# A change to a kernel

A Trainium2 kernel in raw Bass. Each change is traced through the code before it is run; then its result is given, and at the end why.

## The inputs

From the reference program:

~~~python
kernel_name = 'mk_xattn_ffn_d2_seqx_r4_8f49d8'
~~~

The reference program's inputs, by name, type and shape:

~~~text
x: float32 [8, 256, 256]
ctx_768: float32 [8, 256, 192]
mask_BxS_bf1: bool [8, 256]
mask_BxS2_bf1: bool [8, 256]
L0_xattn_Wq: float32 [256, 128]
L0_xattn_Wk: float32 [192, 128]
L0_xattn_Wv: float32 [192, 256]
L0_xattn_W_film_in: float32 [256, 512]
L0_xattn_b_film_in: float32 [512]
L0_xattn_W_film_out: float32 [256, 512]
L0_xattn_b_film_out: float32 [512]
L0_xattn_g_norm_in: float32 [256]
L0_xattn_b_norm_in: float32 [256]
L0_xattn_g_norm_out: float32 [256]
L0_xattn_b_norm_out: float32 [256]
L0_xattn_g_ffn: float32 [256]
L0_xattn_b_ffn: float32 [256]
L0_xattn_W1: float32 [256, 1024]
L0_xattn_b1: float32 [1024]
L0_xattn_W2: float32 [1024, 256]
L0_xattn_b2: float32 [256]
L0_xattn_log_dt: float32 [256]
L0_xattn_A_re: float32 [256, 64]
L0_xattn_A_im: float32 [256, 64]
L0_xattn_C_re: float32 [256, 64]
L0_xattn_C_im: float32 [256, 64]
L0_xattn_D_skip: float32 [256]
L0_xattn_mod_gate: float32 []
L0_ffn_q_nw: float32 [255, 256]
L0_ffn_q_nb: float32 [255]
L0_ffn_q_w1: float32 [256, 256, 16]
L0_ffn_q_b1: float32 [256, 16]
L0_ffn_q_w2: float32 [256, 16, 256]
L0_ffn_q_b2: float32 [256, 256]
L0_ffn_k_nw: float32 [255, 256]
L0_ffn_k_nb: float32 [255]
L0_ffn_k_w1: float32 [256, 256, 16]
L0_ffn_k_b1: float32 [256, 16]
L0_ffn_k_w2: float32 [256, 16, 256]
L0_ffn_k_b2: float32 [256, 256]
L0_ffn_v_nw: float32 [255, 256]
L0_ffn_v_nb: float32 [255]
L0_ffn_v_w1: float32 [256, 256, 16]
L0_ffn_v_b1: float32 [256, 16]
L0_ffn_v_w2: float32 [256, 16, 256]
L0_ffn_v_b2: float32 [256, 256]
L0_ffn_f_nw: float32 [255, 256]
L0_ffn_f_nb: float32 [255]
L0_ffn_f_w1: float32 [256, 256, 16]
L0_ffn_f_b1: float32 [256, 16]
L0_ffn_f_w2: float32 [256, 16, 256]
L0_ffn_f_b2: float32 [256, 256]
L1_xattn_wq: float32 [256, 256]
L1_xattn_bq: float32 [256]
L1_xattn_wk: float32 [192, 256]
L1_xattn_bk: float32 [256]
L1_xattn_wv: float32 [192, 256]
L1_xattn_bv: float32 [256]
L1_xattn_wo: float32 [256, 256]
L1_xattn_bo: float32 [256]
L1_ffn_router_w: float32 [256, 8]
L1_ffn_router_bias: float32 []
L1_ffn_gate_w: float32 [8, 256, 128]
L1_ffn_up_w: float32 [8, 256, 128]
L1_ffn_down_w: float32 [8, 128, 256]
L1_ffn_s_gate_w: float32 [256, 512]
L1_ffn_s_up_w: float32 [256, 512]
L1_ffn_s_down_w: float32 [512, 256]
~~~

## The kernel

This version passes the check below. Parts that the changes do not touch are left out, as marked.

~~~python
from contextlib import ExitStack
import numpy as np
import concourse.bass as bass
from concourse import mybir
ALU = mybir.AluOpType
ACT = mybir.ActivationFunctionType
AX_X = mybir.AxisListType.X
F32 = mybir.dt.float32
BF16 = mybir.dt.bfloat16
I32 = mybir.dt.int32
U8 = mybir.dt.uint8
P = 128
B = 8
S = 256
D = 256
DCTX = 192
CP = DCTX // 2
ST = S // P
DC = D // P
NT = B * ST
# ... lines 21 to 28 left out
NN, NL, LW, DEPTH = 255, 256, 16, 8
# ... lines 30 to 56 left out
def wait_apart(eng, handle, value):
    eng.to_reg(value)
    eng.wait_ge(handle, 1)
    eng.wait_ge(handle, value)
def in_turns(eng, step, count=B):
# ... lines 62 to 74 left out
    def mark(self, ins):
        self.n += 1
        ins.then_inc(self.s, 1)
        return self.n
    def wait(self, n=None):
# ... lines 80 to 83 left out
    def wait_apart(self):
        wait_apart(self.eng, self.s, self.base + self.n)
    def end(self):
        assert self.n == self.per, f"the turn has {self.n} steps"
class Core:
    def __init__(self, nc, ctx, dram):
        self.nc, self.ctx, self.dram, self.own = nc, ctx, dram, []
# ... lines 91 to 96 left out
        self.loads = [self.sem("x_loaded"), self.sem("ctx_loaded")]
        self.setup = self.sem("constants_set")
# ... lines 99 to 102 left out
    def sb(self, ctx, name, shape, dt=F32, side="left"):
        return ctx.enter_context(self.nc.sbuf_tensor(name, shape, dt, side=side))
    def shared(self, ctx, name, *parts):
        sizes = [[int(np.prod(shape)) for shape in part] for part in parts]
        whole = self.sb(ctx, name, [P, max(sum(n) for n in sizes)])
        views = []
        for part, n in zip(parts, sizes):
            at = 0
            for shape, k in zip(part, n):
                v = whole[:, at:at + k]
                if len(shape) == 2:
                    v = v.rearrange("p (a b) -> p a b", a=shape[0])
                if len(shape) == 3:
                    v = v.rearrange("p (a b c) -> p a b c", a=shape[0], b=shape[1])
                views.append(v)
                at += k
        return views
    def ps(self, ctx, name, shape, dt=F32):
        return ctx.enter_context(self.nc.psum_tensor(name, shape, dt))
    def sem(self, name):
        handle = self.nc.alloc_semaphore(name=name)
        self.own.append(handle)
        return handle
    def lasting_sem(self, name):
        return self.nc.alloc_semaphore(name=name)
    def phase(self, stage, *args, **kwargs):
        self.own = []
        stage(self, *args, **kwargs)
        self.nc.clear_and_free_semaphores(self.own)
        self.nc.all_engine_barrier()
    def flag(self, name, per=1):
        return Signal(self.sem(name), per)
# ... lines 135 to 145 left out
        def sb(name, shape, dt=F32):
            return core.sb(ctx, "a_" + name, shape, dt)
# ... lines 148 to 194 left out
def first_stage(core, ctx, kr, ki, weights, leaves, tokens):
    nc, dram = core.nc, core.dram
    R = H0 * ST
    HALF = R // 2
    HD = D // 2
    with ExitStack() as own:
        def sb(name, shape, dt=F32):
            return core.sb(own, name, shape, dt)
        def shared(name, *parts):
            return core.shared(own, name, *parts)
# ... lines 205 to 222 left out
        part = [part0, part1]
# ... lines 224 to 236 left out
        st, mv = sb("a_stats", [P, 2, ST, 6]), sb("a_mean_var", [P, 2, ST, 2])
# ... lines 238 to 240 left out
        xnT, qk, score = sb("a_xnT", [P, DC, S]), sb("a_qk", [P, 2, S]), sb("a_score", [P, R, S])
# ... lines 242 to 246 left out
        log_in, fields, kdft_in, x_first = (core.sem("s4_" + n) for n in (
            "log_dt_in", "fields_in", "kernel_dft_in", "x_first_in"))
        chain, tables_built, picked = (core.sem("s4_" + n) for n in ("steps", "leaf_tables", "picks"))
        asked, given, g_blank, khalf = (core.sem("s4_" + n) for n in (
            "act_asked", "act_given", "G_blank", "K_half"))
        tables, kdone, kevac, fdone, spectrum_in = (core.sem("s4_" + n) for n in (
            "tables", "k", "k_evac", "f", "spectrum_in"))
        film_set = core.sem("a_film_set")
        sig = core.flag
        masks, bias_cast, bias_rest = (core.sem("a_" + n) for n in ("masks", "bias_cast",
# ... lines 257 to 273 left out
        dn_ps, dn_sb = sig("a_down_ps"), sig("a_down")
        o_var, o_rs, o_sb, done = sig("a_o_var"), sig("a_o_rstd"), sig("a_o"), sig("a_done")
# ... lines 276 to 282 stand in the diff
            return (ksb[NA * q:NA * (q + 1)].rearrange("a (h d) c -> a h d c", h=2)[:, :, d],
                    pk[:, d, :, 2 * q:2 * q + 2].rearrange("a d h c -> a h d c"))
        with nc.Block() as block:
            @block.sync
            def _(sp):
# ... lines 288 to 304 left out
            def _(pool):
                do = Chain(pool, core.sem("a_pool_steps"))
# ... lines 307 to 334 left out
                def root(n, var, rs, i):
# ... lines 336 to 338 left out
                    pool.tensor_scalar(off[:, n, :], off[:, n, :], -1.0, None, ALU.mult
                                       ).then_inc(rs.s, 1)
# ... lines 341 to 366 left out
                def step(i):
# ... lines 368 to 371 left out
                    if has(z):
# ... lines 373 to 378 left out
                        do(pool.tensor_tensor(out[:], out[:], g_out[:].unsqueeze(1)
                                              .to_broadcast(wide), ALU.mult))
# ... lines 381 to 387 stand in the diff
                        pool.tensor_tensor(f_out[:, :, D:2 * D], f_out[:, :, D:2 * D],
# ... lines 389 to 431 left out
            def _(act):
# ... lines 433 to 467 left out
                def projected(f):
                    reached(act, xT_ps, f)
                    act.activation(xnT[:], pA[:], ACT.Copy).then_inc(xT_sb.s, 1)
# ... lines 471 to 581 left out
            def _(dve):
                do = Chain(dve, chain)
                def stats(buffer, mean_var, tiles, src, signal):
# ... lines 585 to 632 left out
                def step(i):
# ... lines 634 to 645 left out
                    if has(z):
# ... lines 647 to 651 left out
                        stats(st[:, 1], mv[:, 1], range(ST), lambda t: xr[:, t, :], o_var)
# ... lines 653 to 655 left out
                    if has(m):
# ... lines 657 to 664 left out
                        do.wait()
                        dve.tensor_tensor(x1[:], x1[:], pW[:, 0:2, 1, :], ALU.add
# ... lines 667 to 673 stand in the diff
                            eight(b, r)
                            take(r, range(R))
# ... lines 676 to 814 left out
            def _(pe):
# ... lines 816 to 825 left out
                def values(f, g):
                    at = f * S + g * P
# ... lines 828 to 876 left out
                def step(i):
# ... lines 878 to 984 left out
                    if has(m):
# ... lines 986 to 990 left out
                        for t in range(ST):
                            for part in range(2):
                                for k in range(2):
                                    last = pe.matmul(pA[:, t, :],
# ... lines 995 to 997 left out
                                                     stop=(part == 1 and k == 1))
# ... lines 999 to 1004 left out
                for i in STEPS:
                    step(i)
def standard_factors(core, pool, do, out, hold, var):
    do(rstd_of(pool, do, out, var, core.minus_half[:]))
    do(pool.tensor_tensor(hold, var, out, ALU.mult))
    do.mark(pool.tensor_tensor(hold, hold, out, ALU.mult))
    do.wait_apart()
    do(pool.tensor_scalar(hold, hold, D / (D - 1), None, ALU.mult))
    do.mark(pool.tensor_tensor(hold, hold, core.plus_half[:], ALU.pow))
# ... lines 1014 to 1019 stand in the diff
        self.factor = core.sb(ctx, "token_factor", [P, NT])
class Norms:
    def __init__(self, core, ctx, name, kinds, tiles=ST):
        self.core, self.kinds, self.tiles = core, kinds, tiles
        self.st = core.sb(ctx, name + "_stats", [P, tiles, 6])
        self.mv = core.sb(ctx, name + "_mean_var", [P, kinds, tiles, 2])
        self.rstd = core.sb(ctx, name + "_rstd", [P, kinds, tiles])
        self.half = core.sb(ctx, name + "_minus_half", [P, tiles])
        self.var = core.flag(name + "_var", kinds)
        self.rs = core.flag(name + "_rs", kinds)
    def stats(self, dve, do, n, src):
        for t in range(self.tiles):
            do.mark(dve.bn_stats(self.st[:, t, :], src(t)))
        do.wait_apart()
        for t in range(self.tiles):
            last = dve.bn_aggr(self.mv[:, n, t, :], self.st[:, t, :])
        last.then_inc(self.var.s, 1)
    def root(self, pool, do, i, n):
        reached_apart(pool, self.var, i, n + 1)
        rstd_of(pool, do, self.rstd[:, n, :], self.mv[:, n, :, 1], self.half[:]
                ).then_inc(self.rs.s, 1)
    def normal(self, dve, i, n, dst, src):
        reached(dve, self.var, i, n + 1)
        reached(dve, self.rs, i, n + 1)
        for t in range(self.tiles):
            last = dve.tensor_scalar(dst[:, t, :], src(t), self.mv[:, n, t, 0:1],
                                     self.rstd[:, n, t:t + 1], ALU.subtract, ALU.mult)
        return last
GROUP = 8
NG8 = NL // GROUP
PAIRS8 = NG8 // 2
UNITS = NT + NG8 - 1
# ... lines 1052 to 1055 left out
TOKEN = D + 1
XW = D + 4
# ... lines 1058 to 1064 stand in the diff
    def __init__(self, core, ctx):
        self.path = core.sb(ctx, "leaf_path", [P, 2, NL], BF16)
        self.table = core.sb(ctx, "leaf_table", [P, 2, NG8 + 1], BF16)
        self.tri = core.sb(ctx, "earlier_rows", [P, P], BF16)
        self.unit_leaf = core.sb(ctx, "unit_leaf", [P, NG8])
        self.group_no = core.sb(ctx, "group_no", [P, NG8])
# ... lines 1071 to 1074 left out
        self.ints = core.sb(ctx, "leaf_ints", [P, 2 + 4 + NT + 2 * NG8], I32)
        self.power = core.sb(ctx, "word_powers", [P, WORDS], I32)
        self.bit = core.sb(ctx, "word_bits", [P, WORDS])
    def build(self, pool, do):
        do(pool.memset(self.path[:], 0.0))
        for level in range(DEPTH):
            nodes = 1 << level
            for c in range(1 if level < DEPTH - 1 else 2):
                for half, sign in enumerate((-1.0, 1.0)):
                    here = self.path[:, c, :].rearrange("p (a h i) -> p a h i", a=nodes, h=2)
                    here = here[:, :, half, :]
# ... lines 1086 to 1090 left out
        for h in range(2):
            here = self.table[:, h, 0:NG8]
# ... lines 1093 to 1098 left out
        do(pool.affine_select(out=self.tri[:], in_=self.tri[:], compare_op=ALU.is_gt, fill=0.0,
                              base=0, pattern=[[1, P]], channel_multiplier=-1))
# ... lines 1101 to 1103 left out
        here = self.bit[:]
        do(pool.memset(here, 1.0))
        do(pool.affine_select(out=here, in_=here, compare_op=ALU.is_ge, fill=0.0, base=0,
                              pattern=[[-WORD, WORDS]], channel_multiplier=1))
        do(pool.affine_select(out=here, in_=here, compare_op=ALU.is_ge, fill=0.0, base=WORD - 1,
                              pattern=[[WORD, WORDS]], channel_multiplier=-1))
# ... lines 1110 to 1131 left out
class GroupWeights:
# ... lines 1133 to 1141 left out
    def load_pair(self, sp, f, pair):
        at = (f * PAIRS8 + pair) * P
# ... lines 1144 to 1149 left out
    def load_biases(self, sp):
        for f in range(4):
            at = f * PAIRS8 * P
            rows = self.rows[at:at + PAIRS8 * P, DC * GH:DC * GH + 2]
            sp.dma_start(self.b1[:, f, :].rearrange("p (g c) -> p g c", c=2),
                         rows.rearrange("(g p) c -> p g c", p=P)).then_inc(self.b1_in, 16)
class Places:
    def __init__(self, core, ctx, nf):
        self.groups = core.sb(ctx, f"groups{nf}", [P, nf, NT, NG8], BF16)
        self.earlier = core.sb(ctx, f"earlier_groups{nf}", [P, nf, NT + 1, NG8], BF16)
class Routing:
    NF = 3
    ITEMS = B + 2 * B
    def __init__(self, core, ctx, tokens, leaves, places, rows, leaf_i, nw, xnT, banks):
        self.core, self.tokens, self.leaves = core, tokens, leaves
        self.places, self.rows, self.leaf_i, self.nw, self.xnT = places, rows, leaf_i, nw, xnT
# ... lines 1166 to 1172 stand in the diff
        self.psT = psX[0][:].rearrange("p (c s) -> p c s", c=DC)
        self.psG = psX[1][:, 0:ST * (NG8 + 1)].rearrange("p (t g) -> p t g", t=ST)
        self.psL, self.psS = ([b[:].rearrange("p (c s) -> p c s", c=2) for b in part]
                              for part in (psL, psS))
        self.loaded = [core.sem(f"r_loaded{f}") for f in range(self.NF)]
        (self.ready, self.var, self.rs, self.norm, self.T_ps, self.T_sb, self.L_ps, self.side_sb,
         self.S_ps, self.leaf_sb, self.G_ps, self.G_sb, self.routed, self.leaves_known) = (
            core.sem("r_" + n) for n in ("ready", "var", "factor_out", "norm", "T_ps", "T_sb", "L_ps",
                                         "side_sb", "S_ps", "leaf_sb", "G_ps", "G_sb", "routed",
# ... lines 1182 to 1188 stand in the diff
            sp.dma_start(self.nw[:, n, :, :], dram[f"L0_ffn_{f}_nwT"]
                         .rearrange("(c p) n -> p c n", p=P)).then_inc(self.loaded[n], 16)
            nbs = dram[f"L0_ffn_{f}_nb"].rearrange("(n a) -> n a", a=1)
            sp.dma_start(self.nb[:, n, 0:1], nbs[0:P]).then_inc(self.loaded[n], 16)
# ... lines 1193 to 1202 stand in the diff
    def act_find(self, act, n):
        act.wait_ge(self.S_ps, n + 1)
# ... lines 1205 to 1208 left out
    def act(self, act):
        for i in range(self.ITEMS + 1):
            if i < B:
                self.act_turned(act, i)
# ... lines 1213 to 1234 stand in the diff
                                     ALU.subtract, ALU.mult)
        last.then_inc(self.norm, 1)
# ... lines 1237 to 1243 stand in the diff
                                  ).then_inc(self.ready, 1)
            dve.wait_ge(self.ready, 2 * (f + 1))
# ... lines 1246 to 1248 left out
        for c, k in enumerate((P, self.MASKED)):
# ... lines 1250 to 1252 left out
    def dve_take(self, dve, do, n):
# ... lines 1254 to 1256 left out
        at = slice(b * ST, (b + 1) * ST)
        do.mark(dve.tensor_copy(groups[:, f, at, :], self.psG[:, :, 0:NG8]))
        dve.tensor_copy(self.rows[:, at, leaf_at(f)], self.psG[:, :, NG8]).then_inc(self.G_sb, 1)
# ... lines 1260 to 1267 left out
    def dve_leaves(self, dve):
        dve.wait_ge(self.G_sb, self.ITEMS)
# ... lines 1270 to 1306 left out
    def pe_look_up(self, pe, n):
        pe.wait_ge(self.leaf_sb, n + 1)
        if n:
            pe.wait_ge(self.G_sb, n)
# ... lines 1311 to 1319 left out
        self.core, self.leaf_i = core, leaf_i
        self.slots = [core.sb(ctx, f"leaf_bias{n}", [P, 3, ST, D], side="right")
                      for n in range(self.AHEAD)]
# ... lines 1323 to 1336 left out
class LastBiases:
    def __init__(self, core, leaf_i, weights):
        self.core, self.leaf_i, self.weights = core, leaf_i, weights
        self.added = core.lasting_sem("last_biases_added")
    def pool_ahead(self, pool):
        for t in range(NT):
            pool.indirect_dma_start(
                self.core.x[:, t, :], None, self.core.dram["group_b2"],
                bass.IndirectOffsetOnAxis(self.leaf_i[:, t, 3:4], 0),
                compute_op=ALU.add).then_inc(self.added, 16)
    def sync_ahead(self, sp):
        self.weights.load(sp)
# ... lines 1349 to 1355 stand in the diff
            return core.sb(own, f"{name}_{n}", shape, dt)
        run = [sb(f"start{n}", [P, NG8 // 2 + NG8]) for n in range(2)]
# ... lines 1358 to 1368 stand in the diff
        psX, psH = ([core.ps(own, f"{name}_ps{w}{n}", [P, 512]) for n in range(2)] for w in "XH")
        psY = [core.ps(own, f"{name}_psY{n}", [P, 512]) for n in range(3)]
        psZ = core.ps(own, f"{name}_psZ", [P, 512])
        counted, count_in, ranked, steps_at, words_ps, words_in = (
            core.sem(f"{name}_{n}") for n in ("counted", "count_in", "ranked", "steps_at", "words_ps",
                                              "words_in"))
# ... lines 1375 to 1381 stand in the diff
        route = None
        if tokens:
            route = Routing(core, own, tokens, leaves, places, rows, leaf_i, nw, xnT,
                            (psX, psH, psY[1:3]))
        pair_base = weights.loads
        weights.loads += nf
# ... lines 1388 to 1391 left out
        def last_unit(t):
            return min(t + NG8 - 1, UNITS - 1)
# ... lines 1394 to 1402 left out
        def next_group(eng, found, f, u, group):
            if u == 0:
                return 0
            at = u - 1
            bit = eng.alloc_register(f"{name}_bit{f}_{u}")
            here = eng.alloc_register(f"{name}_group{f}_{u}")
            eng.reg_alu(bit, found[f][at // WORD], at % WORD, ALU.logical_shift_right)
            eng.reg_alu(bit, bit, 1, ALU.bitwise_and)
            eng.reg_add(here, group, bit)
            return eng.snap(here, min_val=max(0, u - NT + 1), max_val=min(u, NG8 - 1))
        with nc.Block() as block:
            @block.gpsimd
            def _(pool):
                def place(f):
# ... lines 1417 to 1423 stand in the diff
                            bass.IndirectOffsetOnAxis(slot_i[:, f, t:t + 1], 0),
                            rows[:, t, 0:width(first + f)], None).then_inc(placed[f], 16)
                def give_back(f):
                    for t in range(NT):
                        pool.wait_ge(token_in, f * NT + t + 1)
                        pool.wait_ge(y_sb, no(f, last_unit(t)) + 1)
# ... lines 1430 to 1449 stand in the diff
                    n = f * NT + t
                    if t == 0:
                        sp.wait_ge(placed[f], 16 * NT)
                    if n >= RING:
                        sp.wait_ge(x_ps, n - RING + 1)
                        sp.wait_ge(token_in, n - RING + 1)
                    sp.dma_start(xs[n % RING][:, 0:width(first + f)],
                                 core.sorted_x[first + f][t * P:(t + 1) * P, :]
                                 ).then_inc(tile_in[n % RING], 16)
# ... lines 1459 to 1461 left out
                if route:
                    route.sync(sp)
# ... lines 1464 to 1480 left out
            def _(act):
# ... lines 1482 to 1530 left out
            def _(dve):
                do = Chain(dve, chain)
                LOW = NG8 // 2
                here = at[:].rearrange("p t g -> p (t g)")
                def starts(f, k):
                    if k == 0:
                        dve.wait_ge(counted, f + 1)
                        dve.tensor_copy(run[0][:, LOW + 1:], psZ[:, 0:NG8 - 1]
                                        ).then_inc(count_in, 1)
                        dve.wait_ge(count_in, f + 1)
                    for n in ((0, 1), (2, 3, 4))[k]:
                        old, new = run[n % 2], run[1 - n % 2]
                        by = 1 << n
                        do(dve.tensor_tensor(new[:, LOW:], old[:, LOW:],
                                             old[:, LOW - by:LOW - by + NG8], ALU.add))
                def steps(f, k):
                    if k == 0:
                        do(dve.tensor_scalar(reach[:], run[1][:, LOW:], -HALF_K, 1.0 / P, ALU.add,
                                             ALU.mult))
                        do(dve.tensor_scalar(reach[:], reach[:], ROUND, ROUND, ALU.add,
                                             ALU.subtract))
                        do(dve.scalar_tensor_tensor(reach[:], reach[:], float(NT - 1),
                                                    leaves.group_no[:], ALU.min, ALU.add))
                    else:
                        for j in range(2):
                            do.mark(dve.tensor_scalar(below[:, j], reach[:],
                                                      leaves.row_no[:, j:j + 1], None, ALU.is_le))
                        do.wait()
                        do(dve.tensor_reduce(passed[:], below[:], AX_X, ALU.add))
                        dve.tensor_tensor(step[:, f:f + 1], passed[:, 1:2], passed[:, 0:1],
                                          ALU.subtract).then_inc(steps_at, 1)
                def slots(f, k):
                    if k == 0:
                        dve.wait_ge(ranked, f + 1)
                        ranks = psZ if f else psY[0]
                        do(dve.tensor_tensor(at[:], ranks[:].rearrange("p (t g) -> p t g", g=NG8),
                                             run[1][:, LOW:].unsqueeze(1)
                                             .to_broadcast([P, NT, NG8]), ALU.add))
                        do(dve.tensor_tensor(here, here, places.groups[:, f]
                                             .rearrange("p t g -> p (t g)"), ALU.mult))
                    else:
                        do(dve.tensor_reduce(slot[:, f, :], at[:], AX_X, ALU.add))
                        dve.tensor_copy(slot_i[:, f, :], slot[:, f, :]).then_inc(slots_in, 1)
                def pack(f):
                    dve.wait_ge(words_ps, f + 1)
                    dve.tensor_copy(words[0:1, :, f], (psZ if f else psX[0])[0:1, 0:WORDS]
                                    ).then_inc(words_in, 1)
# ... lines 1578 to 1603 stand in the diff
                    n = no(f, u)
                    dve.wait_ge(h_act, n + 1)
                    if n >= 2:
                        dve.wait_ge(y_ps, n - 1)
                    dve.scalar_tensor_tensor(hT[n % 2][:], xT[:, DC, bass.ds(g * -P + u * P, P)],
# ... lines 1609 to 1624 stand in the diff
                if route:
                    route.dve_first(dve, do)
                    for i in range(route.ITEMS + 2):
                        if i + 2 < B:
                            route.dve_normal(dve, i + 2)
                        if i < route.ITEMS:
                            route.dve_sides(dve, i)
                        if i >= 2:
                            route.dve_take(dve, do, i - 2)
# ... lines 1634 to 1637 left out
                        if i == B + 5:
                            slots(0, 0)
                        if i == B + 6:
                            slots(0, 1)
                        if i == B + 7:
                            steps(0, 0)
                        if i == B + 8:
# ... lines 1645 to 1650 stand in the diff
                        starts(0, k)
                    for k in range(2):
                        steps(0, k)
                    for k in range(2):
                        slots(0, k)
                    pack(0)
# ... lines 1657 to 1663 left out
                order = [(f, u) for f in range(nf) for u in range(UNITS)]
                for n, (f, u) in enumerate(order):
# ... lines 1666 to 1679 left out
            def _(pe):
                def turn(f, t):
                    n = f * NT + t
                    pe.wait_ge(tile_in[n % RING], 16 * (n // RING + 1))
# ... lines 1684 to 1710 left out
                def count(f):
                    if route:
                        pe.wait_ge(route.routed, f + 1)
                    if f == 1:
                        pe.wait_ge(count_in, 1)
                    if f > 1:
                        pe.wait_ge(words_in, f)
                    pe.matmul(psZ[:, 0:NG8], core.ones_bf[:], places.earlier[:, f, NT, :],
                              start=True, stop=True).then_inc(counted, 1)
                def rank(f):
                    if f:
                        pe.wait_ge(count_in, f + 1)
                    out = psZ if f else psY[0]
                    pe.matmul(out[:], leaves.tri[:], places.groups[:, f].rearrange("p t g -> p (t g)"),
                              start=True, stop=False)
                    pe.matmul(out[:], core.ones_bf[:],
                              places.earlier[:, f, 0:NT, :].rearrange("p t g -> p (t g)"),
                              start=False, stop=True).then_inc(ranked, 1)
                def words_of(f):
# ... lines 1730 to 1732 left out
                    elif route:
                        pe.wait_ge(route.T_sb, B)
# ... lines 1735 to 1737 left out
                                         start=True, stop=True)
                    last.then_inc(words_ps, 1)
# ... lines 1740 to 1754 stand in the diff
                    for i in range(route.ITEMS + 2):
                        if i < route.ITEMS:
                            route.pe_logits(pe, i)
                        if i + 1 < B:
                            route.pe_turn(pe, i + 1)
                        if 1 <= i <= route.ITEMS:
                            route.pe_follow(pe, i - 1)
                        if i >= 2:
                            route.pe_look_up(pe, i - 2)
                        if i == B + 3:
                            count(0)
# ... lines 1766 to 1772 stand in the diff
                    words_of(0)
                found = [read_words(pe, 0)]
                pe.wait_ge(slots_in, 1)
                if route:
                    pe.wait_ge(route.G_sb, route.ITEMS)
                    pe.wait_ge(route.leaf_sb, route.ITEMS)
                    pe.wait_ge(route.side_sb, route.ITEMS)
                order = [(f, u) for f in range(nf) for u in range(UNITS)]
# ... lines 1781 to 1798 left out
def token_attention(core, leaves, weights, places, rows, leaf_i, biases):
    nc, dram = core.nc, core.dram
    MASKED, SLOTS4 = 127, 4
    with ExitStack() as own:
        def sb(n, shape, dt=F32):
            return core.sb(own, "t_" + n, shape, dt)
# ... lines 1805 to 1819 left out
        loaded, ready = core.sem("t_loaded"), core.sem("t_ready")
        qkv_in = [core.sem(f"t_qkv_in{n}") for n in range(SLOTS4)]
        whole = core.sem("t_qkv_whole")
        qk_ps, qk_sb = ([core.sem(f"t_{w}{n}") for n in "qk"] for w in ("ps_", "sb_"))
        (s_ps, max_sb, p_sb, pT_ps, pT_sb, o_ps, y_sb, kept, yT_ps, yT_sb, l_ps, side_sb,
         f_ps, leaf_sb, g_ps, g_sb) = (
            core.sem("t_" + n) for n in ("s_ps", "max_sb", "p_sb", "pT_ps", "pT_sb",
                                         "o_ps", "y_sb", "y_kept", "yT_ps", "yT_sb", "l_ps",
                                         "side_sb", "f_ps", "leaf_sb", "g_ps", "g_sb"))
        mchain, ychain, cchain = (core.sem("t_dve_" + n) for n in ("max", "y", "count"))
        QKV = 3 * 16
        with nc.Block() as block:
            @block.sync
            def _(sp):
# ... lines 1834 to 1853 left out
            def _(pool):
# ... lines 1855 to 1859 left out
            def _(act):
# ... lines 1861 to 1895 left out
            def _(dve):
# ... lines 1897 to 1905 left out
                def result(b):
# ... lines 1907 to 1909 left out
                    for t in range(ST):
                        here = rows[:, b * ST + t, 0:D]
# ... lines 1912 to 1940 left out
                def take(b):
                    do = Chain(dve, cchain, b, 3)
                    dve.wait_ge(g_ps, b + 1)
                    at = slice(b * ST, (b + 1) * ST)
                    do.mark(dve.tensor_copy(places.groups[:, 0, at, :], psG[:, :, 0:NG8]))
                    dve.tensor_copy(rows[:, at, leaf_at(3)], psG[:, :, NG8]).then_inc(g_sb, 1)
# ... lines 1947 to 1979 left out
            def _(pe):
# ... lines 1981 to 2072 left out
def past(eng, signal, count):
    if count > 0:
        eng.wait_ge(signal.s, count)
# ... lines 2076 to 2079 left out
        def sb(n, shape):
            return core.sb(ctx, "c_" + n, shape, side="right")
# ... lines 2082 to 2102 left out
def second_attention(core, weights, last, ahead):
    nc, dram = core.nc, core.dram
    PAIRS = H1 // 2
    with ExitStack() as own:
        def sb(n, shape, dt=F32):
            return core.sb(own, "c_" + n, shape, dt)
        wq, wk, wv, wo, bq, bk, bv, bo = weights.buffers
        loaded, N_LOADS = weights.loaded, weights.LOADS
        xn, xnT = sb("xn", [P, ST, D]), sb("xnT", [P, DC, S])
# ... lines 2112 to 2123 left out
        ready, blank = core.sem("c_ready"), core.sem("c_blank")
        fetched = [core.sem(f"c_fetched{b}") for b in range(B)]
# ... lines 2126 to 2134 left out
        nchain, dchain, pchain = (core.sem("c_" + n) for n in ("dve_norm", "dve", "pool"))
        READY = 1 + 4
        with nc.Block() as block:
            @block.sync
            def _(sp):
# ... lines 2140 to 2147 left out
            def _(pool):
# ... lines 2149 to 2155 left out
                def front_root(b):
                    do = Chain(pool, pchain, b, 1)
                    reached(pool, norms.var, b)
                    rstd_of(pool, do, norms.rstd[:, 0, :], norms.mv[:, 0, :, 1], norms.half[:]
                            ).then_inc(norms.rs.s, 1)
# ... lines 2161 to 2186 left out
            def _(act):
                def turned_x(b):
                    reached(act, xT_ps, b)
                    act.activation(xnT[:], psY[0][:], ACT.Copy).then_inc(xT_sb.s, 1)
# ... lines 2191 to 2232 left out
            def _(dve):
                def rows_of(b):
                    return lambda t: core.x[:, b * ST + t, :]
                def statistics(b):
# ... lines 2237 to 2245 left out
                    last.then_inc(norms.var.s, 1)
# ... lines 2247 to 2288 left out
                for t in v:
                    dve.memset(t[:], 0.0).then_inc(blank, 1)
                dve.memset(top[:], 0.0).then_inc(blank, 1)
                dve.wait_ge(blank, 3)
                for t in v:
                    dve.memset(t[:, :, :, SUM_ROW:SUM_ROW + 1], 1.0).then_inc(blank, 1)
                statistics(0)
                normalise(0)
                dve.wait_ge(blank, 5)
# ... lines 2298 to 2334 left out
            def _(pe):
# ... lines 2336 to 2344 left out
                def value_product(b):
# ... lines 2346 to 2348 left out
                    for g in range(ST):
                        for k in range(2):
                            at = b * S + g * P
# ... lines 2352 to 2354 left out
                def head_product(out, w, src, n, signal):
                    for c in range(2):
                        at = (2 * n + c) * P
# ... lines 2358 to 2513 left out
MT = 4
MS = MT * P
# ... lines 2516 to 2521 left out
        def sb(n, shape, dt=F32):
            return core.sb(ctx, "m_" + n, shape, dt)
# ... lines 2524 to 2547 left out
def moe(core, weights):
    nc, dram = core.nc, core.dram
    TURNS = B * S // MS
    with ExitStack() as own:
        def sb(n, shape, dt=F32):
            return core.sb(own, "m_" + n, shape, dt)
        gate, up, down, router, bias, lower = weights.buffers
        loaded, N_LOADS = weights.loaded, weights.LOADS
        xn, xnT = sb("xn", [P, MT, D]), sb("xnT", [P, DC, MS])
# ... lines 2557 to 2568 left out
        ready = core.sem("m_ready")
        sig = core.flag
        norm, t_ps, t_sb, r_ps, cen, exps, weights, shared, out_sb = (
# ... lines 2572 to 2575 left out
        stored = core.sem("m_stored")
        nchain, dchain, pchain = core.sem("m_dve_norm"), core.sem("m_dve"), core.sem("m_pool")
        DVE_STEPS, POOL_STEPS = 21, 1
        out = dram["out"].rearrange("b (t p) d -> p (b t) d", p=P)
        with nc.Block() as block:
            @block.sync
            def _(sp):
                with sp.Fori(0, TURNS) as i:
                    reached(sp, out_sb, i)
                    sp.dma_start(out[:, bass.ds(i * MT, MT), :], acc[:]).then_inc(stored, 16)
                sp.wait_ge(stored, 16 * TURNS)
            @block.gpsimd
            def _(pool):
# ... lines 2589 to 2595 left out
            def _(act):
# ... lines 2597 to 2618 left out
            def _(dve):
# ... lines 2620 to 2669 left out
                def step(i, b):
                    do = Chain(dve, dchain, i, DVE_STEPS)
                    product(i, 0)
                    for u in range(NU):
# ... lines 2674 to 2679 left out
                        if u == NH - 1:
                            reached(dve, d_ps, i, NH)
                            dve.wait_ge(stored, 16 * i)
                            dve.tensor_tensor(acc[:], psX[:], core.x[:, bass.ds(i * MT, MT), :],
                                              ALU.add).then_inc(shared.s, 1)
# ... lines 2685 to 2706 left out
            def _(pe):
# ... lines 2708 to 2762 left out
def program(nc, dram):
    with ExitStack() as ctx:
        core = Core(nc, ctx, dram)
        leaf_i = core.sb(ctx, "leaf_rows", [P, NT, 4], I32)
        with ExitStack() as tables:
            leaves = Leaves(core, tables)
            tokens = TokenFactors(core, tables)
# ... lines 2770 to 2774 left out
            with ExitStack() as ffn:
                weights = GroupWeights(core, ffn)
                rows = core.sb(ffn, "token_rows", [P, NT, XW])
                with ExitStack() as gathered:
                    with ExitStack() as placing:
                        places = Places(core, placing, 3)
                        biases = LeafBiases(core, gathered, leaf_i)
                        core.phase(group_products, "gq", 0, 3, leaves, weights, places, rows,
                                   biases, tokens=tokens, leaf_i=leaf_i)
# ... lines 2784 to 2862 left out
~~~

## The check

Each version is built for the chip and then run in the instruction-level simulator with its race detector on. The run must end, and the outputs must be finite and agree with the reference within bounds. A version can fail by a data race, a semaphore race, a deadlock, NaN or inf, wrong values, a read of memory that it has not written, or a refusal by the build. The simulator fills memory that was never written with NaN and refuses most reads of bytes that still belong to an earlier tile.

## Change 1, to the kernel above

~~~diff
--- before.py
+++ after.py
@@ -276,7 +276,7 @@
         n_var = sig("a_next_var")
         def has(n):
             return 0 <= n < B
-        STEPS = range(-2, B + 3)
+        STEPS = range(-2, B + 2)
         scale = float(DH0) ** -0.5
         def k_part(n, q):
             d = slice(n * HD // 2, (n + 1) * HD // 2)
@@ -381,7 +381,7 @@
                         pool.tensor_tensor(x_z, x_z, out[:], ALU.add).then_inc(done.s, 1)
                     if ST <= i + 3 < B:
                         factors(i + 3)
-                    if 0 <= i - 4 < B - 1:
+                    if 0 <= i - 4 < NEXT:
                         next_factors(i - 4)
                     if has(m):
                         reached(pool, fout_sb, m)
@@ -667,7 +667,7 @@
                                           ).then_inc(x1_sb.s, 1)
                     if ST <= i + 3 < B:
                         x_stats(i + 3)
-                    if 0 <= i - 3 < B - 1:
+                    if 0 <= i - 3 < NEXT:
                         next_stats(i - 3)
                     if has(b):
                         for r in (1, 2):
@@ -1014,6 +1014,7 @@
     do.wait_apart()
     do(rstd_of(pool, do, hold, hold, core.minus_half[:]))
     return pool.tensor_tensor(out, out, hold, ALU.mult)
+NEXT = B - 2
 class TokenFactors:
     def __init__(self, core, ctx):
         self.mv = core.sb(ctx, "token_mean_var", [P, NT, 2])
@@ -1058,7 +1059,7 @@
 def leaf_at(f):
     return (D, D + 2, D + 3, D)[f]
 def width(f):
-    return D + 2 if f in (0, 3) else XW
+    return (D + 2, D + 3, XW, D + 2)[f]
 RIGHT = 0.5
 MARGIN = DEPTH * RIGHT - 1.0
 class Leaves:
@@ -1166,7 +1167,7 @@
         def sb(n, shape, dt=F32):
             return core.sb(ctx, "r_" + n, shape, dt)
         self.nb = sb("nb", [P, self.NF, 2])
-        self.st, self.hold = sb("stats", [P, ST, 6]), sb("hold", [P, ST])
+        self.st, self.hold = sb("stats", [P, NT - NEXT * ST, 6]), sb("hold", [P, ST])
         self.side = [sb(f"side{n}", [P, 2, S], BF16) for n in range(2)]
         self.leaf = [sb(f"leaf{n}", [P, 2, S], BF16) for n in range(2)]
         psX, psL, psS = banks
@@ -1182,7 +1183,7 @@
                                          "leaves_known"))
     MASKED = 127
     def item(self, n):
-        return (n, 0) if n < B else ((n - B) // 2, 1 + (n - B) % 2)
+        return n % B, n // B
     def sync(self, sp):
         dram = self.core.dram
         for n, f in enumerate("qkv"):
@@ -1193,10 +1194,12 @@
             sp.dma_start(self.nb[0:self.MASKED, n, 1:2], nbs[P:NN]).then_inc(self.loaded[n], 16)
     def pool(self, pool):
         do = Chain(pool, self.core.sem("r_pool"))
-        q = slice((B - 1) * ST, NT)
-        wait_apart(pool, self.var, 1)
-        standard_factors(self.core, pool, do, self.tokens.factor[:, q], self.hold[:],
-                         self.tokens.mv[:, q, 1]).then_inc(self.rs, 1)
+        for b in range(NEXT, B):
+            q = slice(b * ST, (b + 1) * ST)
+            wait_apart(pool, self.var, b - NEXT + 1)
+            standard_factors(self.core, pool, do, self.tokens.factor[:, q], self.hold[:],
+                             self.tokens.mv[:, q, 1]).then_inc(self.rs, 1)
+            pool.wait_ge(self.rs, b - NEXT + 1)
     def act_turned(self, act, b):
         act.wait_ge(self.T_ps, b + 1)
         act.activation(self.xnT[:, b], self.psT, ACT.Copy).then_inc(self.T_sb, 1)
@@ -1213,22 +1216,23 @@
             if i:
                 self.act_find(act, i - 1)
     def dve_first(self, dve, do):
-        mv, last_b = self.tokens.mv, (B - 1) * ST
-        for t in range(ST):
-            do.mark(dve.bn_stats(self.st[:, t, :], self.core.x[:, last_b + t, :]))
-        do.wait_apart()
-        for t in range(ST):
-            last = dve.bn_aggr(mv[:, last_b + t, :], self.st[:, t, :])
-        last.then_inc(self.var, 1)
         self.dve_normal(dve, 0)
         self.dve_normal(dve, 1)
+        mv = self.tokens.mv
+        for t in range(NEXT * ST, NT):
+            do.mark(dve.bn_stats(self.st[:, t - NEXT * ST, :], self.core.x[:, t, :]))
+        do.wait_apart()
+        for t in range(NEXT * ST, NT):
+            last = dve.bn_aggr(mv[:, t, :], self.st[:, t - NEXT * ST, :])
+            if t % ST == ST - 1:
+                last.then_inc(self.var, 1)
         self.leaves.convert(dve, do)
         do(dve.memset(self.places.earlier[:, :, 0, :], 0.0))
         do(dve.tensor_copy(self.rows[:, :, TOKEN], self.leaves.token_no[:]))
     def dve_normal(self, dve, b):
-        if b == B - 1:
-            dve.wait_ge(self.var, 1)
-            dve.wait_ge(self.rs, 1)
+        if b >= NEXT:
+            dve.wait_ge(self.var, b - NEXT + 1)
+            dve.wait_ge(self.rs, b - NEXT + 1)
         for n in range(b * ST, (b + 1) * ST):
             last = dve.tensor_scalar(self.rows[:, n, 0:D], self.core.x[:, n, :],
                                      self.tokens.mv[:, n, 0:1], self.tokens.factor[:, n:n + 1],
@@ -1237,7 +1241,7 @@
     def dve_sides(self, dve, n):
         f = self.item(n)[1]
         nb = self.nb
-        if n == 0 or n == B or n == B + 1:
+        if n % B == 0:
             dve.wait_ge(self.loaded[f], 16 * 3)
             for c, k in enumerate((P, self.MASKED)):
                 dve.tensor_scalar(nb[0:k, f, c:c + 1], nb[0:k, f, c:c + 1], -1.0, None, ALU.mult
@@ -1349,7 +1353,7 @@
 def group_products(core, name, first, nf, leaves, weights, places, rows, beside, gelu=False,
                    tokens=None, leaf_i=None):
     nc = core.nc
-    RING, EARLY = 4, 3
+    RING, EARLY = 6, 3
     HALF_K = 0.5 * (P - 1)
     with ExitStack() as own:
         def sb(n, shape, dt=F32):
@@ -1358,11 +1362,16 @@
         reach, below = sb("reach", [P, NG8]), sb("below", [P, 2, NG8])
         passed, step = sb("passed", [P, 2]), sb("step", [P, nf])
         words = sb("words", [1, WORDS, nf], I32)
-        at, slot = sb("at", [P, NT, NG8]), sb("slot", [P, nf, NT])
+        slot = sb("slot", [P, nf, NT])
         slot_i, token_i = sb("slot_i", [P, nf, NT], I32), sb("token_i", [P, nf, NT], I32)
         xs = [sb(f"x{n}", [P, XW]) for n in range(RING)]
         xT, nw = core.shared(own, f"{name}_xT", [[DC + 1, NT * P]], [[3, DC, NN]])
-        y, xnT = core.shared(own, f"{name}_y", [[NT * D]], [[B, DC, S]])
+        if nf > 1:
+            y0, y1, xnT, at = core.shared(own, f"{name}_y", [[NT * D], [NT * D]],
+                                          [[B, DC, S], [NT, NG8]])
+            ys = [y0, y1]
+        else:
+            ys, xnT, at = [sb("y", [P, NT * D])], None, sb("at", [P, NT, NG8])
         w1 = [sb(f"w1_{n}", [P, DC, P]) for n in range(3)]
         act_h = [sb(f"act{n}", [P, P]) for n in range(2)]
         hT = [sb(f"hT{n}", [P, P]) for n in range(2)]
@@ -1375,7 +1384,7 @@
         slots_in, chain = core.sem(name + "_slots_in"), core.sem(name + "_steps")
         placed = [core.sem(f"{name}_placed{f}") for f in range(nf)]
         tile_in = [core.sem(f"{name}_tile_in{n}") for n in range(RING)]
-        stored = [core.sem(f"{name}_stored{t}") for t in range(NT)]
+        stored = [[core.sem(f"{name}_stored{n}_{t}") for t in range(NT)] for n in range(min(nf, 2))]
         x_ps, x_sb, w_sb, h_ps, h_act, h_sb, y_ps, y_sb, blank, token_in = (
             core.sem(f"{name}_{n}") for n in ("x_ps", "x_sb", "w_sb", "h_ps", "h_act", "h_sb",
                                               "y_ps", "y_sb", "blank", "token_in"))
@@ -1417,7 +1426,7 @@
                     pool.wait_ge(slots_in, f + 1)
                     if route:
                         pool.wait_ge(route.norm, B)
-                        pool.wait_ge(route.G_sb, route.ITEMS if f else B)
+                        pool.wait_ge(route.G_sb, (f + 1) * B)
                     for t in range(NT):
                         pool.indirect_dma_start(
                             core.sorted_x[first + f],
@@ -1430,20 +1439,20 @@
                         pool.indirect_dma_start(
                             core.results[first + f],
                             bass.IndirectOffsetOnAxis(token_i[:, f, t:t + 1], 0),
-                            y[:, t * D:(t + 1) * D], None).then_inc(stored[t], 16)
+                            ys[f % 2][:, t * D:(t + 1) * D], None).then_inc(stored[f % 2][t], 16)
                 if route:
                     route.pool(pool)
-                place(0)
                 for f in range(nf):
-                    if f + 1 < nf:
-                        place(f + 1)
-                    else:
+                    place(f)
+                for f in range(nf):
+                    if f + 1 == nf:
                         if route:
                             pool.wait_ge(route.leaves_known, 1)
                         beside.pool_ahead(pool)
                     give_back(f)
                 for t in range(NT):
-                    pool.wait_ge(stored[t], 16 * nf)
+                    for n, part in enumerate(stored):
+                        pool.wait_ge(part[t], 16 * len(range(n, nf, 2)))
             @block.sync
             def _(sp):
                 def tile(f, t):
@@ -1578,26 +1587,25 @@
                 def rank_later(f, u):
                     if f or nf == 1:
                         return
-                    for k, at_u in ((1, 1), (2, 17)):
-                        if u == at_u:
-                            starts(k, 0)
-                        if u == at_u + 1:
-                            starts(k, 1)
-                        if u == at_u + 2:
-                            steps(k, 0)
-                        if u == at_u + 3:
-                            steps(k, 1)
-                        if u == at_u + 5:
-                            slots(k, 0)
-                        if u == at_u + 6:
-                            slots(k, 1)
-                        if u == at_u + 12:
-                            pack(k)
+                    if u == 3:
+                        pack(1)
+                    if u == 6:
+                        starts(2, 0)
+                    if u == 7:
+                        starts(2, 1)
+                    if u == 8:
+                        steps(2, 0)
+                    if u == 9:
+                        steps(2, 1)
+                    if u == 11:
+                        slots(2, 0)
+                    if u == 12:
+                        slots(2, 1)
+                    if u == 17:
+                        pack(2)
                 def token(f, t):
                     n = f * NT + t
                     dve.wait_ge(tile_in[n % RING], 16 * (n // RING + 1))
-                    if f:
-                        dve.wait_ge(stored[t], 16 * f)
                     dve.tensor_copy(token_i[:, f, t:t + 1], xs[n % RING][:, TOKEN:TOKEN + 1]
                                     ).then_inc(token_in, 1)
                 def leaf_only(f, u, g):
@@ -1609,16 +1617,16 @@
                                              leaves.unit_leaf[:, bass.ds(g, 1)], act_h[n % 2][:],
                                              ALU.is_equal, ALU.mult).then_inc(h_sb, 1)
                 def clear(f, t):
-                    if f:
-                        dve.wait_ge(stored[t], 16 * f)
-                    dve.memset(y[:, t * D:(t + 1) * D], 0.0).then_inc(blank, 1)
+                    if f > 1:
+                        dve.wait_ge(stored[f % 2][t], 16 * (f // 2))
+                    dve.memset(ys[f % 2][:, t * D:(t + 1) * D], 0.0).then_inc(blank, 1)
                 def add(f, u, g):
                     n = no(f, u)
                     dve.wait_ge(y_ps, n + 1)
                     if n:
                         dve.wait_ge(y_sb, n)
                     dve.wait_ge(blank, f * NT + tile_needed(u) + 1)
-                    here = y[:, bass.ds(g * -D + u * D, D)]
+                    here = ys[f % 2][:, bass.ds(g * -D + u * D, D)]
                     dve.tensor_tensor(here, psY[n % 3][:, 0:D], here, ALU.add).then_inc(y_sb, 1)
                 for r in run:
                     do(dve.memset(r[:], 0.0))
@@ -1645,6 +1653,18 @@
                             steps(0, 1)
                         if i == B + 11:
                             pack(0)
+                        if i == 2 * B + 3:
+                            starts(1, 0)
+                        if i == 2 * B + 4:
+                            starts(1, 1)
+                        if i == 2 * B + 6:
+                            slots(1, 0)
+                        if i == 2 * B + 7:
+                            slots(1, 1)
+                        if i == 2 * B + 8:
+                            steps(1, 0)
+                        if i == 2 * B + 9:
+                            steps(1, 1)
                     route.dve_leaves(dve)
                 else:
                     for k in range(2):
@@ -1740,15 +1760,13 @@
                 def rank_later(f, u):
                     if f or nf == 1:
                         return
-                    if u == 4:
-                        rank(1)
-                    if u == 12:
+                    if u == 1:
                         words_of(1)
-                    if u == 16:
+                    if u == 5:
                         count(2)
-                    if u == 20:
+                    if u == 8:
                         rank(2)
-                    if u == 28:
+                    if u == 15:
                         words_of(2)
                 if route:
                     route.pe_turn(pe, 0)
@@ -1766,7 +1784,10 @@
                             rank(0)
                         if i == B + 10:
                             words_of(0)
-                    count(1)
+                        if i == 2 * B + 3:
+                            count(1)
+                        if i == 2 * B + 5:
+                            rank(1)
                 else:
                     count(0)
                     rank(0)
~~~

### Trace

1. The hunks, in order.
- `STEPS` ends at `B + 2`, so steps are -2..9 instead of -2..10.
- `next_factors` and `next_stats` stop at `NEXT = B - 2 = 6` batches.
- `width` becomes (D+2, D+3, XW, D+2).
- The routing `st` grows from 2 to 4 tiles.
- `item(n)` becomes `(n % B, n // B)`.
- `Routing.pool`, `dve_first` and `dve_normal` handle batches 6 and 7 with counts on `var` and `rs`.
- `dve_sides` waits for the loaded biases and negates them at n = 0, 8, 16.
- `RING` becomes 6. `at` moves into the shared buffer, and `y` becomes `ys`.
- `stored` becomes two lists. `place` waits `(f + 1) * B`, and all places precede all `give_back`.
- `token` loses its `stored` wait. `clear` waits only for f > 1.
- Ranking of f = 1 moves into the routing loops; ranking of f = 2 moves to earlier units, on DVE and PE.

2. First stage. `next_stats(i - 3)` for batches 0..5 runs at i = 3..8, and `next_factors(i - 4)` at i = 4..9. Step 9 is the last of `range(-2, 10)`, so both finish. Is batch 7 still completed by the `has(z)` parts? The definition of z is left out. With z = i - 2, the last is z = 7 at i = 9. The printed lines do not contradict that, and they cannot prove it.

3. Factors of batches 6 and 7. `dve_normal(0)` and `dve_normal(1)` now come first; both are below `NEXT`, so they use factors from the previous phase. The loop t = 12..15 writes `st[:, 0..3]`, matching `NT - NEXT * ST = 4`. `do.wait_apart()` separates `bn_stats` from `bn_aggr`. `var` rises at t = 13 and t = 15. Pool waits 1, then 2. Is `hold` overwritten while still read? The first trip's last instruction reads `hold` and raises `rs`; `pool.wait_ge(self.rs, 1)` precedes the second trip. DVE waits `var` and `rs` at 1 for b = 6 and at 2 for b = 7. Pool runs `route.pool` before any `place`, so no cycle forms.

4. Item order. Items 0..7 are f = 0, 8..15 are f = 1, 16..23 are f = 2. `dve_sides` waits `ready` at 2, 4, 6 at n = 0, 8, 16; two increments per f meet it. `dve_take` writes `groups[:, f, at, :]` and `rows[:, at, leaf_at(f)]`. The `earlier` update is left out; consecutive batches of one f already occurred for f = 0, so its dependency shape is known. The weight wait inside `pe_logits` is left out too; if it were keyed to n = B + 1, f = 2 would go unguarded, but no printed line shows that.

5. Placing. `place(1)` runs after `slots_in` 2 and `G_sb` 16, while items 22 and 23 may still write column D + 3. It reads `rows[:, t, 0:D + 3]`, columns 0..D+2, which holds f = 1's leaf at D + 2 and leaves out D + 3. Closed by the new `width`. `place(2)` waits 24 and reads everything. The DRAM shape of `sorted_x` is left out; the load uses its full row against `0:width(...)`, and the former f = 0 width shows a size that varies with f.

6. Shared buffer. `y0` takes floats 0..4095 and `y1` 4096..8191. In the other part `xnT` is 8*2*256 = 4096 floats at 0, and `at` is 16*32 = 512 floats at 4096, so `at` lies under `y1` for t = 0 and 1. Could `clear(1, 0)` hit a live `at`? The last use is `slots(2, 0)` and `slots(2, 1)` at f = 0, u = 11 and 12. The call site of `clear` is left out. In the old code, though, `clear(1, t)` waited for `stored[t]`, which depended on `y_sb` at `last_unit(0) = 31`. DVE issues in order, so that call had to stand after the add of unit 31; the untouched call site is therefore past u = 12. The reduce that reads `at` is a `do` step, followed by the dependent `slot_i` copy. Closed.
The `xnT` to `y0` overlap is the old one, and DVE has taken all items before units begin. For nf = 1, `xnT` is None and only `Routing` uses it; `at` and `y` get their own tensors.

7. Give-back. f = 0 and f = 2 use `ys[0]` and `stored[0]`; f = 1 uses `ys[1]` and `stored[1]`. `clear(2, t)` waits `stored[0][t]` at 16. The f = 2 store needs `y_sb` of f = 2, hence that clear, so two DMAs never share the count in flight. Final waits are 32 and 16, or 16 for nf = 1. `token` writes `token_i[:, f, t]`, a separate column per f, so the removed wait guarded nothing there.

8. Pool order. Pool sits in `place(2)` until `slots_in` is 3, at DVE unit 12 of f = 0. Does DVE need a `give_back` before then? Its `stored` waits exist only for f = 2. Sync needs `placed` only. No cycle.

9. Ranking f = 1. `dve_take(15)` is at DVE i = 17; PE `count(1)` at i = 19 waits `routed` 2 and `count_in` 1. DVE `starts(1, 0)` at i = 19 follows `dve_take(17)`, which needs PE look-up 17, issued in PE i = 19 before the count. PE `rank(1)` at i = 21 waits `count_in` 2. `slots(1, 0)` at 22 waits `ranked` 2; steps end at i = 25, and the loop has i = 0..25. `pack(0)` at i = 19 precedes `starts(1, 0)`; its words are in psX[0], not psZ. `run`, `reach` and `below` of f = 0 were finished by i = 16.

10. psZ afterwards. `count(1)`, copy, `rank(1)`, `slots(1, 0)`, `words_of(1)` at u = 1, `pack(1)` at u = 3, `count(2)` behind `words_in` 2 at u = 5, copy at u = 6, `rank(2)` behind `count_in` 3 at u = 8, `slots(2, 0)` at u = 11, `words_of(2)` at u = 15, `pack(2)` at u = 17. The waits inside `words_of` for f = 1 and f = 2 are left out, including the one that keeps it behind `slots(1, 0)`; the change does not touch them, and unit numbers alone order nothing between engines.

11. Deadlock by unit lag? PE unit 5 needs DVE unit 3, PE unit 8 needs DVE unit 6, PE unit 15 needs DVE unit 12. The old gaps were 3, 3 and 5. A cycle requires DVE by unit 3, 6 or 12 to need a PE product issued two or more units later. DVE's unit work waits on `h_act` and `y_ps` of its own or older units as printed; the skew is left out. No cycle shown.

12. Ring and resources. With 6 slots, tile n waits `x_ps` and `token_in` at n - 5, and readers wait `16 * (n // 6 + 1)`. Consistent. SBUF grows by 14336 bytes for `y1` net of `at`, 2080 for `xs` and 48 for `st`; the total cannot be formed. Semaphores grow by 18 in this phase.

13. No fault is established. The riskiest access is `at` under `y1`, closed by the clear's position after unit 31; next is `place(1)` against column D + 3, closed by `width`. The remaining risk is in unprinted lines: z, the `pe_logits` waits, unit skew and space. The forecast is a pass.

Verdict before the run: it passes the check (chance of passing: 77 in 100).

### Result

The version passed the check. It also gave the right result on a Trainium2 chip.

## Why change 1 passed

A near version failed with a semaphore race:

~~~text
SemaphoreRace: DVE (I-12354) waits for semaphore $143 gq_stored0 >= 16, which can be met by Pool (I-5026) (incremented it to 16) and also by Pool (I-5106) (incremented it to 32): on hardware the wait may pass after either.
~~~

From that version to this one:

~~~diff
--- before.py
+++ after.py
@@ -1385,5 +1385,5 @@
         placed = [core.sem(f"{name}_placed{f}") for f in range(nf)]
         tile_in = [core.sem(f"{name}_tile_in{n}") for n in range(RING)]
-        stored = [core.sem(f"{name}_stored{t}") for t in range(NT)]
+        stored = [[core.sem(f"{name}_stored{n}_{t}") for t in range(NT)] for n in range(min(nf, 2))]
         x_ps, x_sb, w_sb, h_ps, h_act, h_sb, y_ps, y_sb, blank, token_in = (
             core.sem(f"{name}_{n}") for n in ("x_ps", "x_sb", "w_sb", "h_ps", "h_act", "h_sb",
@@ -1440,5 +1440,5 @@
                             core.results[first + f],
                             bass.IndirectOffsetOnAxis(token_i[:, f, t:t + 1], 0),
-                            ys[f % 2][:, t * D:(t + 1) * D], None).then_inc(stored[t], 16)
+                            ys[f % 2][:, t * D:(t + 1) * D], None).then_inc(stored[f % 2][t], 16)
                 if route:
                     route.pool(pool)
@@ -1452,5 +1452,6 @@
                     give_back(f)
                 for t in range(NT):
-                    pool.wait_ge(stored[t], 16 * nf)
+                    for n, part in enumerate(stored):
+                        pool.wait_ge(part[t], 16 * len(range(n, nf, 2)))
             @block.sync
             def _(sp):
@@ -1618,5 +1619,5 @@
                 def clear(f, t):
                     if f > 1:
-                        dve.wait_ge(stored[t], 16 * (f - 1))
+                        dve.wait_ge(stored[f % 2][t], 16 * (f // 2))
                     dve.memset(ys[f % 2][:, t * D:(t + 1) * D], 0.0).then_inc(blank, 1)
                 def add(f, u, g):
~~~

The riskiest place is the reuse of `ys[0]`. `clear(2, t)` must not run before the f = 0 result DMA of tile t has read it. With two buffers the f = 1 store goes out of `ys[1]` and needs nothing from `clear(2, t)`.

The near version counted all stores of a tile on one `stored[t]`, and `clear` waited `16 * (f - 1)`, which is 16 for f = 2. The f = 0 store raises it to 16 and the f = 1 store to 32, and neither depends on that wait. The message names this on `gq_stored0`: Pool I-5026 and Pool I-5106 can both meet DVE I-12354's wait. The deciding rule: an increment that a wait did not count must be ordered after the wait or after the increments that the wait counted, and the f = 1 store is ordered after neither. The Trainium skill's DMA page warns of the same on hardware, since partial completions of two DMAs in flight can fill one count.

The passing version increments `stored[f % 2][t]`, and `clear` waits `16 * (f // 2)`. For f = 2 that is `stored[0][t]` at 16, which only f = 0 has raised. The f = 2 store cannot come early, because `give_back` waits for `y_sb` of f = 2, and `add` waits for `blank`, hence for that clear. In the original kernel the single `y` gave this protection: each `clear(f, t)` waited for the previous store before the next could be produced.

The trace in hindsight. The forecast was right. Step 7 decided it: separate `stored` lists, the wait at 16, and the f = 2 store lying behind its own clear. The recount gives 32 and 16 for the final waits, 18 more semaphores, and 14336, 2080 and 48 bytes, all as written. Step 13 ranked `at` under `y1` as riskiest, while the run of the near version points to `stored`. Steps 2, 4, 5, 6, 10, 11 and 12 leaned on left-out lines. The pass settles for the check the definition of z, the `pe_logits` and `words_of` waits, the unit skew and the space; the chip run shows a right result there.

To carry over. When one buffer becomes two alternating ones, recheck every wait on a semaphore that counted uses of the single buffer: the other buffer's DMA may now raise the same count while ordered neither after the wait nor after the increments that it counts, and then one cure is to give each buffer's completions their own semaphore and a recomputed threshold.
